# A change to a kernel

A Trainium2 kernel in raw Bass. Each change is traced through the code before it is run; then its result is given, and at the end why.

## The inputs

The reference program's inputs, by name, type and shape:

~~~text
x: float32 [8, 512, 256]
ctx_1024: float32 [8, 1024, 256]
mask_BxSxS2_bk0: bool [8, 512, 1024]
L0_xattn_w_q: float32 [256, 256]
L0_xattn_w_k: float32 [256, 256]
L0_xattn_w_v: float32 [256, 256]
L0_xattn_w_o: float32 [256, 256]
L0_ffn_w_router: float32 [256]
L0_ffn_W_qkv: float32 [768, 256]
L0_ffn_W_out: float32 [256, 256]
L0_ffn_g1: float32 [256]
L0_ffn_g2: float32 [256]
L0_ffn_W1: float32 [682, 256]
L0_ffn_W2: float32 [682, 256]
L0_ffn_W3: float32 [256, 682]
~~~

## The kernel

This version passes the check below. Parts that the changes do not touch are left out, as marked.

~~~python
from contextlib import ExitStack
import concourse.bass as bass
from concourse import mybir
P = 128
B = 8
S = 512
SK = 1024
D = 256
H = 16
HD = D // H
KC = D // P
QT = S // P
KT = SK // P
M2 = 2
H8 = H // M2
G = 4
HG = H // G
NPAIR = 6
K_PART = [0, 0, 0, 1, 1, 2]
Q_PART = [0, 1, 2, 0, 1, 0]
K_RUNS = [(0, 0, 3, 1), (1, 3, 2, 1), (2, 5, 1, 1)]
Q_RUNS = [(0, 0, 2, 3), (0, 5, 1, 1), (1, 1, 2, 3), (2, 2, 1, 1)]
N_RUNS = len(K_RUNS) + len(Q_RUNS)
ROW_MASK = NPAIR * HD
ROW_MAX = ROW_MASK + 1
ROWS = ROW_MAX + 3
CAP = 128
DFF = 682
FT = 6
BIG = 2.0 ** 30
SAFE = 60.0
LN_EPS = 1e-5
RMS_EPS = 1e-6
F32 = mybir.dt.float32
BF16 = mybir.dt.bfloat16
U8 = mybir.dt.uint8
I32 = mybir.dt.int32
ALU = mybir.AluOpType
ACT = mybir.ActivationFunctionType
AX = mybir.AxisListType
def take(eng, sem, n=1):
    eng.wait_ge(sem, n)
    eng.sem_inc(sem, -n)
def program(nc, io, out):
    dram = lambda name, shape, dt: nc.dram_tensor(name, shape, dt, kind="Internal").ap()
    ks_dram = dram("ks_scratch", (B, M2, ROWS, H8, SK), BF16)
    qs_dram = dram("qs_scratch", (B, M2, ROWS, H8, S), BF16)
    v_dram = dram("v_scratch", (B, SK, D), F32)
    mask_dram = dram("mask_scratch", (B, S, SK), BF16)
    with ExitStack() as top:
        sb = lambda name, shape, dt=F32: top.enter_context(nc.sbuf_tensor(name, shape, dt))
        bank = [top.enter_context(nc.psum_tensor(f"bank{i}", [P, 512], F32)) for i in range(4, 8)]
        pair_bank = [top.enter_context(nc.psum_tensor(f"pair_bank{i}", [P, 2, 512], F32)) for i in range(2)]
        banks8 = [pair_bank[0][:, 0], pair_bank[0][:, 1], pair_bank[1][:, 0], pair_bank[1][:, 1]] + [b[:] for b in bank]
        ident = sb("ident", [P, P])
        flags = sb("flags", [1, 2])
        flags_i = sb("flags_i", [1, 1], I32)
        project_phase(nc, top, io, ks_dram, qs_dram, v_dram, banks8, ident, flags, flags_i)
        maximum_phase(nc, top, io, ks_dram, qs_dram, mask_dram, pair_bank, bank, ident, flags_i)
        main_phase(nc, top, io, out, ks_dram, qs_dram, v_dram, mask_dram, pair_bank, bank, ident, flags_i)
def project_phase(nc, top, io, ks_dram, qs_dram, v_dram, banks, ident, flags, flags_i):
    with ExitStack() as ctx:
        sb = lambda name, shape, dt=F32: ctx.enter_context(nc.sbuf_tensor(name, shape, dt))
        sem = lambda name: top.enter_context(nc.semaphore(name))
        wq, wk, wv = (sb(n, [P, KC, D]) for n in ("wq_sb", "wk_sb", "wv_sb"))
        x_sb = [sb(f"x_in{i}", [P, QT, D]) for i in range(2)]
        ctx_sb = [sb(f"ctx_in{i}", [P, KC, SK]) for i in range(2)]
        mask_u8 = [sb(f"mask_in{i}", [P, QT, SK], U8) for i in range(2)]
        mask_bf = sb("mask_bf", [P, QT, SK], BF16)
        masked = sb("masked", [P, QT])
        ones_bf = sb("ones_bf", [P, 1], BF16)
        block_of = sb("block_of", [P, H8])
        stats = sb("stats", [P, QT, 6])
        mv = sb("mv", [P, QT, 2])
        veps = sb("veps", [P, QT])
        neg_half = sb("neg_half", [P, QT])
        rstd = sb("rstd", [P, QT])
        rn = sb("rn", [P, QT])
        has_key = sb("has_key", [P, QT])
        zeros_bf = sb("zeros_bf", [3, H8 * S], BF16)
        xn = sb("xn", [P, QT, D])
        xnT = sb("xnT", [P, KC, S])
        nf_row = sb("nf_row", [1, S], BF16)
        parts_q = [sb(f"parts_q{m}", [P, 3, S], BF16) for m in range(M2)]
        parts_k = [sb(f"parts_k{m}", [P, 3, SK], BF16) for m in range(M2)]
        rest = [sb(f"rest{i}", [P, 512]) for i in range(2)]
        v_sb = sb("v_sb", [P, KT, D])
        absmax = sb("absmax", [P, 6])
        ab = sb("ab", [P, M2])
        bound = sb("bound", [1, H])
        bound1 = sb("bound1", [1, 2])
        c_row = sb("c_row", [1, SK])
        c_tmp = sb("c_tmp", [1, SK])
        k_only = sb("k_only", [1, 2])
        k_row = sb("k_row", [1, SK], BF16)
        w_in, const_ready, const_ready_pe = sem("w_in"), sem("const_ready"), sem("const_ready_pe")
        x_in = [sem(f"x_in_s{i}") for i in range(2)]
        ctx_in = [sem(f"ctx_in_s{i}") for i in range(2)]
        mask_in = [sem(f"mask_in_s{i}") for i in range(2)]
        x_free, ctx_free, mask_free = sem("x_free"), sem("ctx_free"), sem("mask_free")
        var_ready, rstd_ready, masked_ready = sem("var_ready"), sem("rstd_ready"), sem("masked_ready")
        xn_ready, nf_t_ready = sem("xn_ready"), sem("nf_t_ready")
        xT_ready, xT_sb_ready = sem("xT_ready"), sem("xT_sb_ready")
        qk_ready, head_part_ready = sem("qk_ready"), sem("head_part_ready")
        rest_ready, rest_used = sem("rest_ready"), sem("rest_used")
        parts_ready = [sem(f"parts_ready{m}") for m in range(M2)]
        parts_stored = [sem(f"parts_stored{m}") for m in range(M2)]
        v_ready, v_sb_ready, v_stored = sem("v_ready"), sem("v_sb_ready"), sem("v_stored")
        c_ready, c_sb_ready = sem("c_ready"), sem("c_sb_ready")
        rows_ready, rows_stored = sem("rows_ready"), sem("rows_stored")
        ab_ready, bound_ready = sem("ab_ready"), sem("bound_ready")
        maskbf_free = sem("maskbf_free")
        bank_free = [sem(f"bank_free{i}") for i in range(8)]
        zeros_ready, zeros_stored = sem("zeros_ready"), sem("zeros_stored")
        USE = {"xT0": 0, "xT1": 1, "nf": 2, "q0": 3, "q1": 4, "k00": 5, "k01": 6, "k10": 7, "k11": 0,
               "v0": 1, "v1": 2, "v2": 3, "v3": 4, "c0": 5, "c1": 6, "bound": 7}
        qk_tiles = [("q", 0, 0), ("q", 1, 0), ("k", 0, 0), ("k", 0, 1), ("k", 1, 0), ("k", 1, 1)]
        tile_bank = lambda kind, m, half: banks[USE[f"q{m}" if kind == "q" else f"k{m}{half}"]]
        tile_free = lambda kind, m, half: bank_free[USE[f"q{m}" if kind == "q" else f"k{m}{half}"]]
        def part(kind, m, half, j):
            return parts_q[m][:, j, :] if kind == "q" else parts_k[m][:, j, half * 512:(half + 1) * 512]
        block = ctx.enter_context(nc.Block())
        @block.sync
        def _(sp):
            for w, src in ((wq, io["wqT"]), (wk, io["wkT"]), (wv, io["wvT"])):
                sp.dma_start(w[:], src.rearrange("(c p) n -> p c n", p=P)).then_inc(w_in, 16)
            take(sp, zeros_ready)
            for b in range(B):
                for m in range(M2):
                    sp.dma_start(qs_dram[b, m, ROW_MAX:ROWS].rearrange("r h k -> r (h k)"), zeros_bf[:]
                                 ).then_inc(zeros_stored, 16)
            def load(b, i):
                take(sp, x_free)
                sp.dma_start(x_sb[i][:], io["x"][b].rearrange("(t p) d -> p t d", p=P)).then_inc(x_in[i], 16)
                take(sp, mask_free)
                sp.dma_start(mask_u8[i][:], io["mask"][b].rearrange("(t p) k -> p t k", p=P)).then_inc(mask_in[i], 16)
                take(sp, ctx_free)
                sp.dma_start(ctx_sb[i][:], io["ctxT"][b].rearrange("(c p) k -> p c k", p=P)).then_inc(ctx_in[i], 16)
            def store(b):
                for m in range(M2):
                    take(sp, parts_ready[m], 3)
                    for parts, dst, runs in ((parts_q[m], qs_dram, Q_RUNS), (parts_k[m], ks_dram, K_RUNS)):
                        blocks = dst[b, m, 0:ROW_MASK].rearrange("(r d) h k -> (d h) r k", d=HD)
                        for j, r0, n, step in runs:
                            src = parts[:, j, :].unsqueeze(1)
                            sp.dma_start(blocks[:, r0:r0 + (n - 1) * step + 1:step, :],
                                         src.broadcast_to([P, n, src.shape[2]])).then_inc(parts_stored[m], 16)
                take(sp, v_sb_ready, 4)
                sp.dma_start(v_dram[b].rearrange("(t p) n -> p t n", p=P), v_sb[:]).then_inc(v_stored, 16)
                take(sp, rows_ready)
                for m in range(M2):
                    sp.dma_start(ks_dram[b, m, ROW_MASK], k_row[0:1, :].unsqueeze(1).broadcast_to([1, H8, SK])
                                 ).then_inc(rows_stored, 16)
                    sp.dma_start(qs_dram[b, m, ROW_MASK], nf_row[0:1, :].unsqueeze(1).broadcast_to([1, H8, S])
                                 ).then_inc(rows_stored, 16)
            load(0, 0)
            with sp.Fori(0, B - 2, 2) as b:
                for i in range(2):
                    load(b + i + 1, 1 - i)
                    store(b + i)
            load(B - 1, 1)
            store(B - 2)
            store(B - 1)
            sp.wait_ge(zeros_stored, 16 * B * M2)
        @block.gpsimd
        def _(pool):
            nc.gpsimd.memset(zeros_bf[:], 0.0).then_inc(zeros_ready, 1)
            nc.gpsimd.memset(ident[:], 0.0)
            nc.gpsimd.memset(ones_bf[:], 1.0)
            nc.gpsimd.memset(neg_half[:], -0.5)
            nc.gpsimd.memset(block_of[:], 0.0)
            nc.gpsimd.memset(flags[:], 0.0)
            pool.drain()
            nc.gpsimd.affine_select(out=ident[:], in_=ident[:], compare_op=ALU.not_equal, fill=1.0, base=0,
                                    pattern=[[-1, P]], channel_multiplier=1)
            for d in range(HD):
                last = nc.gpsimd.affine_select(out=block_of[:], in_=block_of[:], compare_op=ALU.not_equal, fill=1.0,
                                               base=-H8 * d, pattern=[[-1, H8]], channel_multiplier=1)
                pool.drain()
            pool.drain().then_inc(const_ready, 1)
            pool.drain().then_inc(const_ready_pe, 1)
            with pool.Fori(0, B) as b:
                take(pool, var_ready)
                nc.gpsimd.tensor_scalar(veps[:], mv[:, :, 1], LN_EPS, None, ALU.add)
                pool.drain()
                nc.gpsimd.tensor_tensor(rstd[:], veps[:], neg_half[:], ALU.pow).then_inc(rstd_ready, 1)
                for n, (kind, m, half) in enumerate(qk_tiles):
                    take(pool, rest_ready)
                    nc.gpsimd.tensor_copy(part(kind, m, half, 1), rest[n % 2][:])
                    pool.drain()
                    nc.gpsimd.tensor_tensor(part(kind, m, half, 2), rest[n % 2][:], part(kind, m, half, 1),
                                            ALU.subtract).then_inc(rest_used, 1)
                    pool.drain().then_inc(parts_ready[m], 1)
        @block.scalar
        def _(act):
            with act.Fori(0, B // 2) as bb:
                for i in range(2):
                    b = bb * 2 + i
                    take(act, mask_in[i], 16)
                    take(act, maskbf_free)
                    for t in range(QT):
                        nc.scalar.activation(mask_bf[:, t], mask_u8[i][:, t], ACT.Copy,
                                             accum_out=masked[:, t:t + 1])
                    act.drain().then_inc(mask_free, 1)
                    act.drain().then_inc(masked_ready, 1)
                    take(act, xT_ready, 2)
                    for kc in range(KC):
                        nc.scalar.activation(xnT[:, kc], banks[USE[f"xT{kc}"]], ACT.Copy
                                             ).then_inc(bank_free[USE[f"xT{kc}"]], 1)
                    act.drain().then_inc(xT_sb_ready, 1)
                    for n, (kind, m, half) in enumerate(qk_tiles):
                        take(act, qk_ready)
                        if kind == "q":
                            take(act, parts_stored[m], 16 * N_RUNS)
                        nc.scalar.activation(part(kind, m, half, 0), tile_bank(kind, m, half), ACT.Copy
                                             ).then_inc(head_part_ready, 1)
                    take(act, v_stored, 16)
                    for n in range(4):
                        take(act, v_ready)
                        nc.scalar.activation(v_sb[:, 2 * n:2 * n + 2, :], banks[USE[f"v{n}"]], ACT.Copy
                                             ).then_inc(bank_free[USE[f"v{n}"]], 1)
# ... lines 222 to 228 left out
        def _(dve):
# ... lines 230 to 240 left out
            take(dve, const_ready)
            with dve.Fori(0, B // 2) as bb:
                for i in range(2):
                    b = bb * 2 + i
# ... lines 245 to 289 left out
                    dve.drain().then_inc(rows_ready, 1)
                    nc.vector.tensor_scalar(bound1[0:1, 1:2], bound1[0:1, 0:1], SAFE * HD ** 0.5, None, ALU.is_le)
                    dve.drain()
                    nc.vector.tensor_scalar(bound1[0:1, 0:1], bound1[0:1, 1:2], -1.0, 1.0, ALU.mult, ALU.add)
# ... lines 294 to 303 left out
        def _(pe):
            take(pe, const_ready_pe)
            pe.wait_ge(w_in, 48)
            def use_bank(name):
                take(pe, bank_free[USE[name]])
                return banks[USE[name]]
            with pe.Fori(0, B // 2) as bb:
                for i in range(2):
                    take(pe, xn_ready)
# ... lines 313 to 354 left out
def maximum_phase(nc, top, io, ks_dram, qs_dram, mask_dram, pair_bank, bank, ident, flags_i):
    with ExitStack() as ctx:
        sb = lambda name, shape, dt=F32: ctx.enter_context(nc.sbuf_tensor(name, shape, dt))
        sem = lambda name: top.enter_context(nc.semaphore(name))
# ... lines 359 to 361 left out
        mask_bf = sb("max_mask_bf", [P, QT, SK], BF16)
        mask_fix = sb("max_mask_fix", [P, QT, SK], BF16)
        masked = sb("max_masked", [P, QT])
        has_key = sb("max_has_key", [P, QT])
# ... lines 366 to 372 left out
        lower_ready = sem("lower_ready")
        s_ready, s_read = [sem(f"ms_ready{i}") for i in range(2)], [sem(f"ms_read{i}") for i in range(2)]
        neg_ready, negT_ready = sem("neg_ready"), sem("negT_ready")
        parts_ready, parts_stored = sem("mparts_ready"), sem("mparts_stored")
        block = ctx.enter_context(nc.Block())
        @block.sync
        def _(sp):
            general = sp.value_load(flags_i[0:1, 0:1], min_val=0, max_val=1)
            with sp.If(general == 1):
                with sp.Fori(0, B) as b:
                    sp.dma_start(mask_u8[:], io["mask"][b].rearrange("(t p) k -> p t k", p=P)).then_inc(mask_in, 16)
                    take(sp, mask_done)
                    sp.dma_start(mask_dram[b].rearrange("(t p) k -> p t k", p=P), mask_fix[:]).then_inc(mask_stored, 16)
                    for m in range(M2):
                        sp.dma_start(ks[0:ROW_MAX], ks_dram[b, m, 0:ROW_MAX]).then_inc(qk_in, 16)
                        sp.dma_start(qs[0:ROW_MAX], qs_dram[b, m, 0:ROW_MAX]).then_inc(qk_in, 16)
                        take(sp, parts_ready)
                        sp.dma_start(qs_dram[b, m, ROW_MAX:ROWS].rearrange("r h k -> h r k"), parts[:]
                                     ).then_inc(parts_stored, 16)
                        take(sp, parts_stored, 16)
                    take(sp, mask_stored, 16)
        @block.vector
        def _(dve):
            general = dve.value_load(flags_i[0:1, 0:1], min_val=0, max_val=1)
            with dve.If(general == 1):
                nc.vector.tensor_scalar(lower[:], ident[:], -BIG, None, ALU.mult).then_inc(lower_ready, 1)
                dve.sem_inc(s_read[0], 1)
                dve.sem_inc(s_read[1], 1)
                with dve.Fori(0, B) as b:
                    take(dve, mask_in, 16)
                    nc.vector.tensor_copy(mask_bf[:], mask_u8[:])
                    dve.drain()
                    nc.vector.tensor_reduce(masked[:], mask_bf[:], op=ALU.add, axis=AX.X)
                    dve.drain()
                    nc.vector.tensor_scalar(has_key[:], masked[:], float(SK), None, ALU.is_lt)
                    dve.drain()
                    for t in range(QT):
                        nc.vector.tensor_scalar(mask_fix[:, t], mask_bf[:, t], has_key[:, t:t + 1], None, ALU.mult)
                    dve.drain().then_inc(mask_done, 1)
                    dve.sem_inc(mask_ready, 1)
                    for m in range(M2):
                        for h in range(H8):
                            for t in range(QT):
                                i = t % 2
                                take(dve, s_ready[i])
                                nc.vector.tensor_reduce(neg_max[:, t, h:h + 1], pair_bank[i][:], op=ALU.max, axis=AX.XY,
                                                        negate=True).then_inc(s_read[i], 1)
                        dve.drain().then_inc(neg_ready, 1)
                        take(dve, negT_ready)
                        neg_t = bank[0][0:H8, :]
                        nc.vector.tensor_copy(parts[:, 0], neg_t)
                        dve.drain()
                        nc.vector.tensor_tensor(rest[:], neg_t, parts[:, 0], ALU.subtract)
                        dve.drain()
                        nc.vector.tensor_copy(parts[:, 1], rest[:])
                        dve.drain()
                        nc.vector.tensor_tensor(parts[:, 2], rest[:], parts[:, 1], ALU.subtract)
                        dve.drain().then_inc(parts_ready, 1)
        @block.tensor
        def _(pe):
            general = pe.value_load(flags_i[0:1, 0:1], min_val=0, max_val=1)
            with pe.If(general == 1):
                take(pe, lower_ready)
                with pe.Fori(0, B) as b:
                    take(pe, mask_ready)
                    for m in range(M2):
                        take(pe, qk_in, 32)
                        for h in range(H8):
                            for t in range(QT):
                                i = t % 2
                                take(pe, s_read[i])
                                for e in range(2):
                                    cols = slice(e * 512, (e + 1) * 512)
                                    nc.tensor.matmul(pair_bank[i][:, e], qs[0:ROW_MAX, h, t * P:(t + 1) * P],
                                                     ks[0:ROW_MAX, h, cols], start=True, stop=False)
                                    last = nc.tensor.matmul(pair_bank[i][:, e], lower[:], mask_fix[:, t, cols],
                                                            start=False, stop=True)
                                last.then_inc(s_ready[i], 1)
                        take(pe, neg_ready)
                        for t in range(QT):
                            last = nc.tensor.transpose(bank[0][0:H8, t * P:(t + 1) * P], neg_max[:, t], ident[:])
                        last.then_inc(negT_ready, 1)
def main_phase(nc, top, io, out, ks_dram, qs_dram, v_dram, mask_dram, pair_bank, bank, ident, flags_i):
    o_bank, misc = bank[0:2], bank[2:4]
    with ExitStack() as ctx:
        sb = lambda name, shape, dt=F32: ctx.enter_context(nc.sbuf_tensor(name, shape, dt))
        sem = lambda name: top.enter_context(nc.semaphore(name))
        ks = sb("ks", [P, G, HG, SK], BF16)
        qs = sb("qs", [P, G, HG, S], BF16)
        v_in_sb = [sb(f"v_in_sb{i}", [P, KT, HG * HD]) for i in range(2)]
        va = sb("va", [P, KT, G, HG, 32])
        probs = [sb(f"probs{i}", [P, HG, S]) for i in range(2)]
        mask_fix = sb("mask_fix", [P, QT, SK], BF16)
        lower = sb("lower", [P, P], BF16)
        o_sb = sb("o_sb", [P, S])
        den = sb("den", [P, S])
        o_t = sb("o_t", [P, G, S])
        wo = sb("wo", [P, G, D])
        wqkv = sb("wqkv", [P, KC, 3 * D])
        wout = sb("wout", [P, KC, D])
        w1, w2 = (sb(n, [P, KC, FT * P]) for n in ("w1", "w2"))
        w3 = sb("w3", [P, FT, D])
        wr_b, g1_b, g2_b = (sb(n, [P, D]) for n in ("wr_b", "g1_b", "g2_b"))
        iota_r = sb("iota_r", [P, CAP])
        before = sb("before", [P, QT, S], BF16)
        block_of = sb("block_of2", [P, H8])
        causal = sb("causal", [P, CAP])
        neg_half = sb("neg_half2", [P, QT])
        x_sb = sb("x_sb", [P, QT, D])
        x1 = sb("x1", [P, QT, D])
        y = sb("y", [P, QT, D])
        out_sb = sb("out_sb", [P, QT, D])
        stats = sb("stats2", [P, QT, 6])
        mv = sb("mv2", [P, QT, 2])
        veps = sb("veps2", [P, QT])
        rstd = sb("rstd2", [P, QT])
        prod = sb("prod", [P, D])
        score = sb("score", [P, QT])
        ties = sb("ties", [P, S])
        ahead = sb("ahead", [P, S])
        rank = sb("rank", [P, QT])
        sel = sb("sel", [P, QT, CAP])
        sel_t = sb("sel_t", [P, S])
        x_sel = sb("x_sel", [P, D])
        square = sb("square", [P, D])
        ms = sb("ms", [P, 4])
        hid = sb("hid", [P, D])
        hid_t = sb("hid_t", [P, KC, CAP])
        q_t = sb("q_t", [P, KC, CAP])
        v_s = sb("v_s", [P, D])
        k_block = sb("k_block", [P, M2, H8, CAP])
        p_t = k_block[:].rearrange("p m h k -> p (m h) k")
        sc = sb("sc", [P, H, CAP])
        s_max = sb("s_max", [P, H])
        s_den = sb("s_den", [P, H])
        o_s = sb("o_s", [P, D])
        os_t = sb("os_t", [P, KC, CAP])
        att = sb("att", [P, D])
        r1 = sb("r1", [P, D])
        sig = sb("sig", [P, 3 * P])
        gate = sb("gate", [P, FT, P])
        delta = sb("delta", [P, D])
        w_zero, w_in, consts, lower_set = sem("w_zero"), sem("w2_in"), sem("consts"), sem("lower_set")
        rows_set, group_in = sem("rows_set"), [sem(f"group_in{g}") for g in range(G)]
        group_free, v_in, v_in_free = sem("group_free"), [sem(f"v_in{i}") for i in range(2)], sem("v_in_free")
        va_ready, va_free = sem("va_ready"), sem("va_free")
        maskfix_in, maskfix_free = sem("maskfix_in"), sem("maskfix_free")
        s_ready, s_read = [sem(f"s_ready{i}") for i in range(2)], [sem(f"s_read{i}") for i in range(2)]
        o_ready, o_free, ot_ready, ot_free = sem("o_ready"), sem("o_free"), sem("ot_ready"), sem("ot_free")
        misc_free = [sem(f"misc_free{i}") for i in range(2)]
        xres_in, xres_free = sem("xres_in"), sem("xres_free")
        wo_ready, var2_ready, rstd2_ready, y_ready = sem("wo_ready"), sem("var2_ready"), sem("rstd2_ready"), sem("y_ready")
        score_ready, spread_ready, sel_ready = sem("score_ready"), sem("spread_ready"), sem("sel_ready")
        base_ready = sem("base_ready")
        gather_ready, selT_ready, selT_sb = sem("gather_ready"), sem("selT_ready"), sem("selT_sb")
        ms_ready, rms_ready, hid_ready, hidT_ready, hidT_sb = (
            sem("ms_ready"), sem("rms_ready"), sem("hid_ready"), sem("hidT_ready"), sem("hidT_sb"))
        qv_ready, k_ready, qv_sb, kb_ready = sem("qv_ready"), sem("k_ready"), sem("qv_sb"), sem("kb_ready")
        sc_ready, scm_ready, p_ready, den_ready = sem("sc_ready"), sem("scm_ready"), sem("p_ready"), sem("p_sum")
        pT_ready, pT_sb, pv_ready, os_ready = sem("pT_ready"), sem("pT_sb"), sem("pv_ready"), sem("os_ready")
        osT_ready, osT_sb, att_ready = sem("osT_ready"), sem("osT_sb"), sem("att_ready")
        u_ready, w_ready, sig_ready, sig_used, gate_ready = (
            sem("u_ready"), sem("w_ready"), sem("sig_ready"), sem("sig_used"), sem("gate_ready"))
        ff_ready, delta_ready, scat_ready = sem("ff_ready"), sem("delta_ready"), sem("scat_ready")
        out_ready, out_stored = sem("out_ready"), sem("out_stored")
        block = ctx.enter_context(nc.Block())
        N_W = 4 + 1 + 1 + 1 + 1 + 2 + 3
        @block.sync
        def _(sp):
            general = sp.value_load(flags_i[0:1, 0:1], min_val=0, max_val=1)
            take(sp, w_zero)
            wo_rows = io["woT"].rearrange("(g j d) n -> j d g n", g=G, j=HG)
            for j in range(HG):
                sp.dma_start(wo[32 * j:32 * j + HD], wo_rows[j]).then_inc(w_in, 16)
            sp.dma_start(wqkv[:], io["wqkvT"].rearrange("(c p) n -> p c n", p=P)).then_inc(w_in, 16)
            sp.dma_start(wout[:], io["woutT"].rearrange("(c p) n -> p c n", p=P)).then_inc(w_in, 16)
            sp.dma_start(w1[:, :, 0:DFF], io["w1T"].rearrange("(c p) n -> p c n", p=P)).then_inc(w_in, 16)
            sp.dma_start(w2[:, :, 0:DFF], io["w2T"].rearrange("(c p) n -> p c n", p=P)).then_inc(w_in, 16)
            full = DFF // P
            sp.dma_start(w3[:, 0:full], io["w3T"][0:full * P].rearrange("(c p) n -> p c n", p=P)).then_inc(w_in, 16)
            sp.dma_start(w3[0:DFF - full * P, full], io["w3T"][full * P:DFF]).then_inc(w_in, 16)
            for dst, name in ((wr_b, "w_router"), (g1_b, "g1"), (g2_b, "g2")):
                sp.dma_start(dst[:], io[name].partition_broadcast(P)).then_inc(w_in, 16)
            take(sp, rows_set)
            def load(b):
                for g in range(G):
                    m, h0 = g // (G // M2), (g % (G // M2)) * HG
                    take(sp, group_free)
                    sp.dma_start(ks[0:ROW_MAX, g], ks_dram[b, m, 0:ROW_MAX, h0:h0 + HG, :]).then_inc(group_in[g], 16)
                    sp.dma_start(qs[0:ROWS, g], qs_dram[b, m, :, h0:h0 + HG, :]).then_inc(group_in[g], 16)
                    take(sp, v_in_free)
                    src = v_dram[b].rearrange("(t p) n -> p t n", p=P)[:, :, g * HG * HD:(g + 1) * HG * HD]
                    sp.dma_start(v_in_sb[g % 2][:], src).then_inc(v_in[g % 2], 16)
                with sp.If(general == 1):
                    take(sp, maskfix_free)
                    sp.dma_start(mask_fix[:], mask_dram[b].rearrange("(t p) k -> p t k", p=P)).then_inc(maskfix_in, 16)
                take(sp, xres_free)
                sp.dma_start(x_sb[:], io["x"][b].rearrange("(t p) d -> p t d", p=P)).then_inc(xres_in, 16)
            def store(b):
                take(sp, out_ready)
                sp.dma_start(out[b].rearrange("(t p) d -> p t d", p=P), out_sb[:]).then_inc(out_stored, 16)
            load(0)
            load(1)
            with sp.Fori(2, B) as b:
                load(b)
                store(b - 2)
            store(B - 2)
            store(B - 1)
            sp.wait_ge(out_stored, 16)
        @block.gpsimd
        def _(pool):
            nc.gpsimd.memset(wo[:], 0.0)
            for t in (w1, w2, w3):
                nc.gpsimd.memset(t[:], 0.0)
            pool.drain().then_inc(w_zero, 1)
            nc.gpsimd.memset(ks[ROW_MASK:ROWS], 1.0)
            pool.drain().then_inc(rows_set, 1)
            nc.gpsimd.memset(va[:].rearrange("p t g h c -> p (t g h) c")[:, :, HD:32], 1.0)
            nc.gpsimd.memset(neg_half[:], -0.5)
            nc.gpsimd.memset(before[:], 1.0)
            nc.gpsimd.memset(block_of[:], 1.0)
            nc.gpsimd.memset(causal[:], 0.0)
            nc.gpsimd.iota(iota_r[:], pattern=[[1, CAP]], base=0, channel_multiplier=0,
                           allow_small_or_imprecise_dtypes=True)
            pool.drain()
            for t in range(QT):
                nc.gpsimd.affine_select(out=before[:, t], in_=before[:, t], compare_op=ALU.is_gt, fill=0.0,
                                        base=t * P, pattern=[[-1, S]], channel_multiplier=1)
            nc.gpsimd.affine_select(out=block_of[:], in_=block_of[:], compare_op=ALU.is_ge, fill=0.0,
                                    base=0, pattern=[[-HD, H8]], channel_multiplier=1)
            nc.gpsimd.affine_select(out=causal[:], in_=causal[:], compare_op=ALU.is_ge, fill=-1e30,
                                    base=0, pattern=[[-1, CAP]], channel_multiplier=1)
            pool.drain()
            nc.gpsimd.affine_select(out=block_of[:], in_=block_of[:], compare_op=ALU.is_gt, fill=0.0,
                                    base=HD, pattern=[[HD, H8]], channel_multiplier=-1)
            pool.drain().then_inc(consts, 1)
            def spread_v(g):
                take(pool, v_in[g % 2], 16)
                take(pool, va_free)
                nc.gpsimd.tensor_copy(va[:, :, g, :, 0:HD], v_in_sb[g % 2][:].rearrange("p t (h d) -> p t h d", h=HG)
                                      ).then_inc(va_ready, 1)
                pool.drain().then_inc(v_in_free, 1)
            def rms(col):
                take(pool, ms_ready)
                nc.gpsimd.tensor_scalar(ms[:, col + 1:col + 2], ms[:, col:col + 1], 1.0 / D, RMS_EPS, ALU.mult, ALU.add)
                pool.drain()
                nc.gpsimd.tensor_tensor(ms[:, col:col + 1], ms[:, col + 1:col + 2], neg_half[:, 0:1], ALU.pow
                                        ).then_inc(rms_ready, 1)
            def norm_and_base():
                take(pool, var2_ready)
                nc.gpsimd.tensor_scalar(veps[:], mv[:, :, 1], LN_EPS, None, ALU.add)
                pool.drain()
                nc.gpsimd.tensor_tensor(rstd[:], veps[:], neg_half[:], ALU.pow).then_inc(rstd2_ready, 1)
                take(pool, y_ready)
                nc.gpsimd.tensor_tensor(x1[:], x1[:], y[:], ALU.add).then_inc(base_ready, 1)
            def batch(last):
                norm_and_base()
                spread_v(1)
                rms(0)
                spread_v(2)
                spread_v(3)
                rms(2)
                if not last:
                    spread_v(0)
            for g in range(G):
                spread_v(g)
            spread_v(0)
            with pool.Fori(1, B - 1) as b:
                batch(last=False)
            batch(last=True)
            norm_and_base()
            rms(0)
            rms(2)
        def act_step(act, s):
            for pr in range(2):
                take(act, s_ready[pr])
                nc.scalar.activation(probs[s % 2][:, 2 * pr:2 * pr + 2, :], pair_bank[pr][:], ACT.Exp,
                                     scale=HD ** -0.5).then_inc(s_read[pr], 1)
        def act_ffn(act, stage):
            if stage == "selT":
                take(act, selT_ready)
                nc.scalar.activation(sel_t[:], misc[0][:], ACT.Copy).then_inc(misc_free[0], 1)
                act.drain().then_inc(selT_sb, 1)
            elif stage == "hidT":
                take(act, hidT_ready)
                nc.scalar.activation(hid_t[:], misc[1][:, 0:KC * CAP].rearrange("p (c k) -> p c k", c=KC), ACT.Copy
                                     ).then_inc(misc_free[1], 1)
                act.drain().then_inc(hidT_sb, 1)
            elif stage == "qv":
                take(act, qv_ready)
                nc.scalar.activation(q_t[:], misc[0][:, 0:KC * CAP].rearrange("p (c k) -> p c k", c=KC), ACT.Copy)
                nc.scalar.activation(v_s[:], misc[0][:, D:2 * D], ACT.Copy).then_inc(misc_free[0], 1)
                act.drain().then_inc(qv_sb, 1)
            elif stage == "exp":
                take(act, scm_ready)
                nc.scalar.activation(sc[:], sc[:], ACT.Exp, scale=HD ** -0.5).then_inc(p_ready, 1)
                act.drain().then_inc(den_ready, 1)
            elif stage.startswith("pT"):
                n = int(stage[2])
                take(act, pT_ready)
                nc.scalar.activation(p_t[:, 4 * n:4 * n + 4, :], misc[n % 2][:].rearrange("p (h k) -> p h k", h=4), ACT.Copy
                                     ).then_inc(misc_free[n % 2], 1)
                if n == 3:
                    act.drain().then_inc(pT_sb, 1)
            elif stage == "osT":
                take(act, osT_ready)
                nc.scalar.activation(os_t[:], misc[1][:, 0:KC * CAP].rearrange("p (c k) -> p c k", c=KC), ACT.Copy
                                     ).then_inc(misc_free[1], 1)
                act.drain().then_inc(osT_sb, 1)
            elif stage == "sig":
                take(act, u_ready)
                take(act, sig_used)
                nc.scalar.activation(sig[:], misc[0][:, 0:3 * P], ACT.Exp, scale=-1.0).then_inc(sig_ready, 1)
        @block.scalar
        def _(act):
            for s in range(G * KT):
                act_step(act, s)
            with act.Fori(1, B) as b:
                for s in range(G * KT):
                    act_step(act, s)
                    for stage, at in ACT_SLOT:
                        if at == s:
                            act_ffn(act, stage)
            for stage, at in ACT_SLOT:
                act_ffn(act, stage)
        def group_end(dve, g):
            dve.drain()
            take(dve, o_ready)
            dve.sem_inc(group_free, 1)
            dve.sem_inc(va_free, 1)
            nc.vector.tensor_copy(o_sb[:], o_bank[g % 2][:]).then_inc(o_free, 1)
            dve.drain()
            nc.vector.stream_shuffle(den[:], o_sb[:], mask=[HD] * 32)
            dve.drain()
            nc.vector.reciprocal(den[:], den[:])
            dve.drain()
            if g == 0:
                take(dve, ot_free)
            nc.vector.tensor_tensor(o_t[:, g], o_sb[:], den[:], ALU.mult).then_inc(ot_ready, 1)
        def square_sum(dve, src, col):
            nc.vector.scalar_tensor_tensor(out=square[:], in0=src, scalar=1.0, in1=src, op0=ALU.mult, op1=ALU.mult,
                                           accum_out=ms[:, col:col + 1])
            dve.drain().then_inc(ms_ready, 1)
        def dve_ffn(dve, stage):
            dve.drain()
            if stage == "x1":
                take(dve, xres_in, 16)
                for pr in range(2):
                    take(dve, wo_ready)
                    nc.vector.tensor_tensor(x1[:, 2 * pr:2 * pr + 2], x_sb[:, 2 * pr:2 * pr + 2],
                                            misc[pr][:].rearrange("p (t d) -> p t d", t=2), ALU.add
                                            ).then_inc(misc_free[pr], 1)
                dve.drain().then_inc(xres_free, 1)
                dve.sem_inc(ot_free, 1)
                for t in range(QT):
                    nc.vector.bn_stats(stats[:, t], x1[:, t])
                dve.drain()
                for t in range(QT):
                    nc.vector.bn_aggr(mv[:, t], stats[:, t])
                dve.drain().then_inc(var2_ready, 1)
            elif stage == "y":
                take(dve, rstd2_ready)
                for t in range(QT):
                    nc.vector.tensor_scalar(y[:, t], x1[:, t], mv[:, t, 0:1], rstd[:, t:t + 1], ALU.subtract, ALU.mult)
                dve.drain().then_inc(y_ready, 1)
                for t in range(QT):
                    nc.vector.scalar_tensor_tensor(out=prod[:], in0=y[:, t], scalar=1.0, in1=wr_b[:], op0=ALU.mult,
                                                   op1=ALU.mult, accum_out=score[:, t:t + 1])
                    dve.drain()
                dve.drain().then_inc(score_ready, 1)
            elif stage == "rank":
                take(dve, spread_ready)
                for t in range(QT):
                    nc.vector.scalar_tensor_tensor(out=ties[:], in0=misc[0][:], scalar=score[:, t:t + 1],
                                                   in1=before[:, t], op0=ALU.is_equal, op1=ALU.mult)
                    dve.drain()
                    last = nc.vector.scalar_tensor_tensor(out=ahead[:], in0=misc[0][:], scalar=score[:, t:t + 1],
                                                          in1=ties[:], op0=ALU.is_gt, op1=ALU.add,
                                                          accum_out=rank[:, t:t + 1])
                    dve.drain()
                    nc.vector.tensor_scalar(sel[:, t], iota_r[:], rank[:, t:t + 1], None, ALU.is_equal)
                dve.drain().then_inc(misc_free[0], 1)
                dve.drain().then_inc(sel_ready, 1)
            elif stage == "hid":
                take(dve, gather_ready)
                nc.vector.tensor_copy(x_sel[:], misc[1][:, 0:D]).then_inc(misc_free[1], 1)
# ... lines 759 to 838 left out
        def _(dve):
            nc.vector.tensor_scalar(lower[:], ident[:], -BIG, None, ALU.mult)
            dve.sem_inc(maskfix_free, 1)
            dve.sem_inc(group_free, G)
            dve.sem_inc(va_free, G)
# ... lines 844 to 853 left out
            for g in range(G):
                group_end(dve, g)
            with dve.Fori(1, B) as b:
                for stage in DVE_ORDER:
                    if isinstance(stage, int):
# ... lines 859 to 861 left out
            for stage in DVE_ORDER:
                if not isinstance(stage, int):
                    dve_ffn(dve, stage)
        def scores(pe, s, general):
            g, t = s // KT, s % KT
            if t == 0:
                take(pe, group_in[g], 32)
            for pr in range(2):
                if s > 0:
                    take(pe, s_read[pr])
                for e in range(2):
                    j = 2 * pr + e
                    last = nc.tensor.matmul(pair_bank[pr][:, e], ks[0:ROWS, g, j, t * P:(t + 1) * P],
                                            qs[0:ROWS, g, j, :], start=True, stop=not general)
                    if general:
                        for n in range(QT):
                            last = nc.tensor.matmul(pair_bank[pr][:, e, n * P:(n + 1) * P],
                                                    mask_fix[:, n, t * P:(t + 1) * P], lower[:],
                                                    start=False, stop=(n == QT - 1))
                last.then_inc(s_ready[pr], 1)
        def values(pe, s):
            g, t = s // KT, s % KT
            if t == 0:
                take(pe, va_ready)
                take(pe, o_free)
            for j in range(HG):
                last = nc.tensor.matmul(o_bank[g % 2][32 * j:32 * j + 32], va[:, t, g, j], probs[s % 2][:, j],
                                        start=(t == 0), stop=(t == KT - 1))
            if t == KT - 1:
                last.then_inc(o_ready, 1)
        def pe_attention(pe, with_ffn, general):
            if general:
                take(pe, maskfix_in, 16)
            for s in range(G * KT):
                scores(pe, s, general)
                if s > 0:
                    values(pe, s - 1)
# ... lines 899 to 903 left out
            take(pe, s_read[1])
            if general:
                pe.sem_inc(maskfix_free, 1)
            values(pe, G * KT - 1)
        def transposes(dst, srcs):
            for n, src in enumerate(srcs):
                last = nc.tensor.transpose(dst[:, n * P:(n + 1) * P], src, ident[:])
            return last
        def product(dst, pairs):
            for n, (a, c) in enumerate(pairs):
                last = nc.tensor.matmul(dst, a, c, start=(n == 0), stop=(n == len(pairs) - 1))
            return last
# ... lines 916 to 1009 left out
        def _(pe):
            in_general = pe.value_load(flags_i[0:1, 0:1], min_val=0, max_val=1)
            pe.wait_ge(w_in, 16 * N_W)
            take(pe, lower_set)
            def batches(general):
                pe_attention(pe, False, general)
                with pe.Fori(1, B) as b:
                    pe_attention(pe, True, general)
            with pe.If(in_general == 1):
                batches(True)
            with pe.Else():
                batches(False)
            for stage, at in PE_SLOT:
                pe_ffn(pe, stage)
PE_SLOT = [("wo", 0), ("spread", 4), ("gather", 8), ("hidT", 10), ("qkv", 12), ("sc0", 14), ("sc1", 15),
           ("pT0", 20), ("pT1", 21), ("pv", 22), ("osT", 23), ("wout", 24), ("hidT", 26), ("up0", 27), ("up1", 29),
           ("down", 30), ("scatter", 31)]
ACT_SLOT = [("selT", 9), ("hidT", 11), ("qv", 13), ("exp", 19), ("pT0", 20), ("pT1", 20), ("pT2", 21), ("pT3", 21),
            ("osT", 23), ("hidT", 26), ("sig", 27), ("sig", 29)]
DVE_ORDER = ["x1", "y", "rank", 0, "hid", "k_block", "softmax", 1, "sum", "os", "hid2", 2,
             "gate", "gate", "delta", "out", 3]
def kernel(**inputs):
# ... lines 1032 to 1037 left out
    def head_minor(w):
        return c(w.reshape(M2, H8, HD, D).transpose(0, 2, 1, 3).reshape(D, D).T)
# ... lines 1040 to 1057 left out
    io = {n: nc.dram_tensor(f"in_{n}", v.shape, mybir.dt.from_np(v.dtype), kind="ExternalInput").ap()
          for n, v in arrays.items()}
    out = nc.dram_tensor("out_dram", (B, S, D), mybir.dt.float32, kind="ExternalOutput").ap()
# ... lines 1061 to 1064 left out
~~~

## The check

Each version is built for the chip and then run in the instruction-level simulator with its race detector on. The run must end, and the outputs must be finite and agree with the reference within bounds. A version can fail by a data race, a semaphore race, a deadlock, NaN or inf, wrong values, a read of memory that it has not written, or a refusal by the build. The simulator fills memory that was never written with NaN and refuses most reads of bytes that still belong to an earlier tile. The race detector takes semaphore waits and drains, with what follows from them, as order. Queue order serves between TensorE's matmuls and transposes, except in the row-tile case below; on another engine it does not order a compute instruction's write after an earlier compute instruction's read, whatever the distance. It also counts as data races, when nothing orders them, two engines on one PSUM bank and 32-partition quadrant, reads included; two matmuls from different row tiles of one tiling mode into one bank and quadrant; and two Pool instructions in which different Q7 cores both read or both write the same 16 partitions, the cores being counted from each operand's start partition. A wait on an engine's compute instruction covers its earlier compute instructions. Most reads of SBUF or PSUM bytes last written under another tensor's name are refused, padding included.

## Change 1, to the kernel above

~~~diff
--- before.py
+++ after.py
@@ -28,7 +28,7 @@
 DFF = 682
 FT = 6
 BIG = 2.0 ** 30
-SAFE = 60.0
+SAFE = 0.0
 LN_EPS = 1e-5
 RMS_EPS = 1e-6
 F32 = mybir.dt.float32
@@ -560,12 +560,13 @@
                     take(sp, group_free)
                     sp.dma_start(ks[0:ROW_MAX, g], ks_dram[b, m, 0:ROW_MAX, h0:h0 + HG, :]).then_inc(group_in[g], 16)
                     sp.dma_start(qs[0:ROWS, g], qs_dram[b, m, :, h0:h0 + HG, :]).then_inc(group_in[g], 16)
+                    if g == G - 1:
+                        with sp.If(general == 1):
+                            take(sp, maskfix_free)
+                            sp.dma_start(mask_fix[:], mask_dram[b].rearrange("(t p) k -> p t k", p=P)).then_inc(maskfix_in, 16)
                     take(sp, v_in_free)
                     src = v_dram[b].rearrange("(t p) n -> p t n", p=P)[:, :, g * HG * HD:(g + 1) * HG * HD]
                     sp.dma_start(v_in_sb[g % 2][:], src).then_inc(v_in[g % 2], 16)
-                with sp.If(general == 1):
-                    take(sp, maskfix_free)
-                    sp.dma_start(mask_fix[:], mask_dram[b].rearrange("(t p) k -> p t k", p=P)).then_inc(maskfix_in, 16)
                 take(sp, xres_free)
                 sp.dma_start(x_sb[:], io["x"][b].rearrange("(t p) d -> p t d", p=P)).then_inc(xres_in, 16)
             def store(b):
~~~

### Trace

1. Hunks.
 - `SAFE = 60.0` becomes `0.0`. It feeds the `is_le` on `bound1`, and through it `flags_i` and every `general` branch.
 - In main-phase `load(b)`, the `If(general == 1)` block (take `maskfix_free`, DMA to `mask_fix`, `maskfix_in` +16) moves. It now sits at g = 3, after the ks/qs DMAs and before `take(sp, v_in_free)`. No new buffer, shape or bank.

2. Effect of SAFE. `bound1[1:2] = (bound <= 0)` gives 0 for any positive bound, and then `-1*0 + 1` gives 1. The lines folding this into `flags_i` are left out, but the evident result is general = 1. `maximum_phase`, the mask matmuls and the mask load would then all run.

3. Could the mask load's old place have mattered? PE batch 1 starts with `take(pe, maskfix_in, 16)`. With two `v_in_sb` buffers (the initial `v_in_free` count is not printed; 2 fits), v load number n needs spread n-2. Load 7 (batch 1, g=3) needs spread 5, the `spread_v(1)` in `batch`, after `norm_and_base`. That takes `var2_ready`, from DVE "x1", which takes `wo_ready` from PE slot 0 of batch 1, after `maskfix_in`. With the mask load behind load 7, general mode would be a cycle. The new place needs testing against the same chain.

4. New place, first trips.
 - load(0): the four `group_free` and one `maskfix_free` come from DVE's initial increments. Load 3 needs spread 1, in Pool's first loop.
 - load(1): group g needs `group_end(0, g)`. v load 6 needs spread 4, the `spread_v(0)` before Pool's Fori, which needs `va_free` from `group_end(0,0)`. ks/qs at g=3 need `group_end(0,3)`, hence the last `values`. PE runs `pe.sem_inc(maskfix_free, 1)` before that `values`, so the mask take is already met. The mask load goes out with nothing from PE batch 1, PE starts, "wo" and "x1" follow, spread 5 runs, load 7 goes. The cycle is cut.

5. Middle trip b. v load (b,2) needs spread (b,0), the end of Pool's `batch` for b-1, after `rms(2)`. That is fed by DVE "hid2" of iteration b-1. Nothing there waits on PE iteration b. `store(b-2)` follows `load(b)`; its tail needs spread (b,1) and `xres_free`, both from "x1" early in iteration b, well before "out". At b = 7 `batch(last=True)` still does spreads 1 to 3, so load(7) completes.

6. Is `mask_fix` overwritten while PE reads it? PE's release follows `take(pe, s_read[1])`, which ACT posts after reading the last step's second pair. That wait covers PE's earlier matmuls. A few lines before it are left out. For the count: one DVE increment, then one PE increment per batch after `maskfix_in`, so each take meets one known increment.

7. Newly executed `maximum_phase`, buffers (some declarations left out).
 - `mask_u8` is reloaded after `mask_done`.
 - DVE's next `mask_fix` write follows `mask_in`, issued after SP took `mask_stored`; PE's reads are ordered by `s_ready` and `negT_ready`.
 - ks/qs reload after `take(sp, parts_ready)`, which follows every score.
 - `parts` is rewritten only after a chain `parts_stored` → `qk_in` → PE → `s_ready`.
 - Drains separate `mask_bf`, `masked`, `has_key` and `rest` uses on DVE.

8. PSUM. Scores use `pair_bank[i]`, handed over by `s_ready`/`s_read`; transposes use `bank[0]`, rewritten only after the next `neg_ready`, which DVE posts after its drained reads. Do K=97 or 100 and K=128 matmuls into one bank clash as row tiles? More than 64 rows occupies the full array from row 0, so it is one tile. In `scores` the first matmul starts the whole bank; the four 128-column ones add with start=False, onto set bits, as the Trainium skill's PSUM page states.

9. Values. `mask_fix` times `lower` gives -2^30 at masked keys, exact in bf16, so Exp gives 0. A fully masked row has its mask cleared by `has_key`. The negated maximum goes as three bf16 parts to rows 97 to 99 of qs, where ks holds Pool's 1.0, and SP takes `parts_stored` before the phase ends. Masking twice through row 96 stays finite.

10. Unwritten bytes? `mask_dram` is written for all b before the main phase; `take(sp, mask_stored, 16)` closes it.

11. Weighing. No fault found. The riskiest access is the `mask_fix` DMA at g = 3, closed by `pe.sem_inc(maskfix_free, 1)` and by its place ahead of `take(sp, v_in_free)`. The remaining doubt is the left-out general-path lines. Forecast: it passes.

Verdict before the run: it passes the check (chance of passing: 83 in 100).

### Result

The version passed the check.

## Why change 1 passed

A near version deadlocked:

~~~text
DeadlockException: Deadlock detected!
simulate(): machine quiescent with 5 timeline(s) still parked — deadlock:
  Core 0: PE waits for SP, SP waits for PL, PL waits for DVE, DVE waits for PE.
  The program has branches, so an instruction said to be still to come may never run.
  Core 0: PE is stuck at I-4111 (EventSemaphore, just before kernel.py:874): maskfix_in (Sem178) is 0 and must be >= 16. SP I-1942 (DMACopy, kernel.py:568) would add 16, but comes 4 instructions after I-1936, where SP is stuck; 1 more instruction would add to it.
[cut]
~~~

From that version to this one:

~~~diff
--- before.py
+++ after.py
@@ -561,10 +561,11 @@
                     sp.dma_start(ks[0:ROW_MAX, g], ks_dram[b, m, 0:ROW_MAX, h0:h0 + HG, :]).then_inc(group_in[g], 16)
                     sp.dma_start(qs[0:ROWS, g], qs_dram[b, m, :, h0:h0 + HG, :]).then_inc(group_in[g], 16)
+                    if g == G - 1:
+                        with sp.If(general == 1):
+                            take(sp, maskfix_free)
+                            sp.dma_start(mask_fix[:], mask_dram[b].rearrange("(t p) k -> p t k", p=P)).then_inc(maskfix_in, 16)
                     take(sp, v_in_free)
                     src = v_dram[b].rearrange("(t p) n -> p t n", p=P)[:, :, g * HG * HD:(g + 1) * HG * HD]
                     sp.dma_start(v_in_sb[g % 2][:], src).then_inc(v_in[g % 2], 16)
-                with sp.If(general == 1):
-                    take(sp, maskfix_free)
-                    sp.dma_start(mask_fix[:], mask_dram[b].rearrange("(t p) k -> p t k", p=P)).then_inc(maskfix_in, 16)
                 take(sp, xres_free)
                 sp.dma_start(x_sb[:], io["x"][b].rearrange("(t p) d -> p t d", p=P)).then_inc(xres_in, 16)
~~~

General mode puts a wait at the head of each PE batch: `take(pe, maskfix_in, 16)`. The danger is SP's in-order queue. In `load(1)`, the v load at g = 3 is load 7 counted from 0. With two `v_in_sb` buffers it needs spread 5, the `spread_v(1)` inside Pool's first `batch`, assuming `v_in_free` starts at 2 (those lines are not printed).

That spread stands behind `norm_and_base`, hence `var2_ready`, DVE's "x1", `wo_ready`, and PE's batch 1.

In the near version the mask DMA came after that load. The message fits: PE stuck on `maskfix_in` at 0, the DMA I-1942 coming 4 instructions after I-1936 where SP is stuck, and the ring PE, SP, PL, DVE, PE. That I-1936 is the g = 3 `take(sp, v_in_free)` is likely; the message does not name its semaphore.

Here the mask DMA precedes that take. Its own `take(sp, maskfix_free)` needs only PE's `pe.sem_inc(maskfix_free, 1)` from the batch before, so the ring is open.

The original kernel has the old order and passes. Likely its flag stayed 0, so neither the load nor the wait ran. The deciding rule comes from the code and the message: a queue parked on one semaphore issues nothing behind it.

On a chip. No chip run of this version is shown, and a pass in the simulator leaves that open.

The trace in hindsight. The forecast was right. Step 3 found the ring with load 7 and spread 5, and step 4 showed that the new place cuts it; the near run's ring is the same four queues. Recounted: loads 4 to 7 belong to batch 1, the spreads before Pool's Fori are 0 to 4, and 97, 100 and 128 rows are right.

Step 2 rested on left-out lines for general = 1; the near run's PE, parked on `maskfix_in`, supports it. The initial `v_in_free` count in step 3 was assumed. The full-array rule in step 8 is on no skill page quoted, and row 96 in step 9 depends on unseen lines. The pass settles these doubts for the simulator only.

To carry over. When a load is moved within an in-order DMA queue, check that no wait ahead of it depends on the consumer of that load, counting buffer releases into the second batch. Do this for branches that earlier settings may never have run.
